# A change to a kernel

A Trainium2 kernel in raw Bass. Each change is traced through the code before it is run; then its result is given, and at the end why.

## The kernel

This version passes the check below. Parts that the changes do not touch are left out, as marked.

~~~python
from contextlib import ExitStack
import concourse.bass as bass
from concourse import mybir
F32 = mybir.dt.float32
F32R = mybir.dt.float32r
BF16 = mybir.dt.bfloat16
I32 = mybir.dt.int32
U32 = mybir.dt.uint32
ACT = mybir.ActivationFunctionType
ALU = mybir.AluOpType
AX = mybir.AxisListType
P = 128
B = 4
L = 512
# ... lines 15 to 23 left out
NS = 16
DR = 16
# ... lines 26 to 34 left out
    def sb(self, name, shape, dt=F32):
        return self.ctx.enter_context(self.nc.sbuf_tensor(f"{self.name}_{name}", shape, dt))
# ... lines 37 to 78 left out
def low_part(eng, dst, src, high):
    return eng.tensor_tensor(dst, src, high.bitcast(F32), ALU.subtract)
def layer_norm(nc, g, name, zT, rms_weight=None, z_dram=None, router=None):
    with Stage(nc, name) as st:
# ... lines 83 to 103 left out
        with st.block() as block:
            @block.sync
            def _(sp):
                if rms:
                    sp.dma_start(w_sb[:], rms_weight.rearrange("(a n) -> a n", a=1).broadcast_to([P, D])).then_inc(consts_in, 16)
# ... lines 109 to 158 left out
            def _(act):
# ... lines 160 to 166 left out
                for r in range(NG):
                    with act.Fori(r * 2, r * 2 + 2) as i:
                        for s in range(2):
                            act.wait_ge(turned[s], i + 2)
                            act.activation(zT[:, :, ds((i * 2 + s) * P, P)],
                                           psT[:, s, :].rearrange("p (k n) -> p k n", k=KD), ACT.Copy).then_inc(taken[s], 1)
# ... lines 173 to 179 left out
            def _(pe):
                if router:
                    pe.wait_ge(router.router_in, router.LOADS * 16 + 1)
                for t in range(NT):
                    pe.wait_ge(z_ready, t + 2)
                    pe.wait_ge(taken[t % 2], t // 2 + 1)
                    for k in range(KD):
                        last = pe.transpose(psT[:, t % 2, k * P:(k + 1) * P], z[:, t, k * P:(k + 1) * P], g.ident[:])
                    last.then_inc(turned[t % 2], 1)
                    if router and t % Q == 0 and t:
                        router.logits.rows_of(pe, t // Q - 1, zT, taken, router.wg)
                    if router and t % Q == 1 and t > 2 * Q:
                        router.logits.turn_back(pe, t // Q - 2)
                if router:
                    router.logits.turn_back(pe, NG - 2)
                    router.logits.rows_of(pe, NG - 1, zT, taken, router.wg)
# ... lines 196 to 204 left out
class Logits:
# ... lines 206 to 213 left out
    def rows_of(self, pe, r, zT, taken, wg):
# ... lines 215 to 220 left out
    def copy_rows(self, act, r):
# ... lines 222 to 224 left out
        act.activation(self.rows[:, r % 2, :], self.psL[:], ACT.Copy).then_inc(self.rows_copied, 1)
    def turn_back(self, pe, r):
        E = self.E
        pe.wait_ge(self.rows_copied, r + 2)
        for j in range(Q):
            t = r * Q + j
            at = t % self.per * E
            pe.transpose(self.psR[:, t // self.per, at:at + E], self.rows[:, r % 2, j * P:(j + 1) * P],
                         self.g.ident[0:E, 0:E]).then_inc(self.done, 1)
class Router:
# ... lines 235 to 243 left out
    def allocate(self, st):
# ... lines 245 to 264 left out
        self.before = st.sb("before", [P, E])
# ... lines 266 to 271 left out
        self.psC = st.ps("psC", [P, R, E])
# ... lines 273 to 306 left out
    def count(self, pe, r):
        R, E = self.TILES, self.E
        pe.wait_ge(self.mask_ready, r + 2)
        pe.matmul(self.psC[:], self.g.earlier[:], self.mask[:], start=True, stop=False, skip_group_check=True)
        for tile in range(R - 1):
            later = R - 1 - tile
            pe.matmul(self.psC[:, tile + 1:R, :], self.g.ones[:], self.mask[:, tile, :].unsqueeze(1).broadcast_to([P, later, E]),
                      start=False, stop=False, skip_group_check=True)
        pe.matmul(self.psC[:], self.g.ones[:], self.before[:].unsqueeze(1).broadcast_to([P, R, E]),
# ... lines 316 to 333 left out
    def on_act(self, act):
        K, R = self.K, self.TILES
        for r in range(self.GROUPS):
# ... lines 337 to 340 left out
            act.activation(self.token_of[:, r, :, 0, :], self.onehot[:], ACT.Copy, scale=self.lane[:])
            for j in range(R):
                ks = slice(j * K, (j + 1) * K)
                last = act.activation(self.token_of[:, r, ks, 1, :], self.onehot[:, ks, :], ACT.Copy, scale=float((r * R + j) * P))
            last.then_inc(self.tokens_ready, 1)
    def place_at(self, eng, dst, n):
        return eng.tensor_scalar(dst, self.places[:], self.place[:, n // self.PER, n % self.PER:n % self.PER + 1], None, ALU.is_equal)
# ... lines 348 to 354 left out
    def choose(self, dve, own, r):
        E, K, C, R, g = self.E, self.K, self.C, self.TILES, self.g
        tiles = slice(r * R, (r + 1) * R)
# ... lines 358 to 360 left out
        spread = lambda ap, n: ap.unsqueeze(2).broadcast_to([P, R, n])
# ... lines 362 to 382 left out
        dve.tensor_tensor(self.onehot[:], self.iota[:].unsqueeze(1).broadcast_to([P, R * K, E]),
                          v(0).rearrange("p j k -> p (j k)").unsqueeze(2).broadcast_to([P, R * K, E]), ALU.is_equal).then_inc(self.onehot_ready, 1)
# ... lines 385 to 389 left out
        for j in range(R):
            own.step(dve.tensor_tensor(self.masked[:, j * K:(j + 1) * K, :], self.onehot[:, j * K:(j + 1) * K, :],
                                       self.psC[:, j, :].unsqueeze(1).broadcast_to([P, K, E]), ALU.mult))
# ... lines 393 to 424 left out
                pool.wait_ge(self.entered, place_in_sequence(n - self.RING) + 2)
            self.place_at(pool, self.at_pool[:, n % self.RING, :], n).then_inc(self.at_pool_ready, 1)
def mixer(nc, g, name, w, x_rows=None, x_in=None):
    ET = D // P
    SLOTS = 5
    STEPS = B * NS
# ... lines 431 to 450 stand in the diff
        bc_rows = st.sb("bc_rows", [P, 4, 2, L])
        bn6 = st.sb("bn6", [P, NT, 6])
        mv = st.sb("mv", [P, NT, 2])
        std = st.sb("std", [P, NT])
        eps = st.sb("eps", [P, 1])
        psY = st.ps("psY", [P, ET, L])
        psD = st.ps("psD", [P, 2, L])
        psC = st.ps("psC", [P, L])
        psA = st.ps("psA", [P, L])
        rows = nc.dram_tensor(f"{name}_rows_of_bc", (B, NS, 2, L), F32).ap()
        weights_in = st.sem("weights_in")
# ... lines 462 to 470 left out
        picks_ready = st.sem("picks_ready")
        item_made = st.sem("item_made")
        item_read = st.sem("item_read")
        u_ready = st.sem("u_ready")
        c_split = st.sem("c_split")
# ... lines 476 to 485 left out
        driven = st.sem("driven")
        decayed = st.sem("decayed")
        scanned = st.sem("scanned")
        c_made = st.sem("c_made")
        weighted = st.sem("weighted")
        pool_weighted = st.sem("pool_weighted")
# ... lines 492 to 510 left out
        def bank(b, et):
            return psA[:] if b else psY[:, et, :]
        with st.block() as block:
            @block.sync
            def _(sp):
# ... lines 516 to 519 left out
                def store_rows(b):
                    sp.wait_ge(item_read, dbl(b) + 2)
                    take_wait(sp, sp_tick)
                    for half in range(2):
                        sp.dma_start(rows[b, :, half, :], x_dbl[DR + half * NS:DR + (half + 1) * NS, :]).then_inc(rows_stored, 16)
                def load_row(b, n):
                    s = b * NS + n
                    if s >= 4:
                        sp.wait_ge(pool_weighted, s - 4 + 2)
                        take_wait(sp, sp_tick)
# ... lines 530 to 536 stand in the diff
                store_rows(0)
                for b in range(B):
                    if b < B - 1:
                        sp.wait_ge(item_made, projected(b, ET - 1) + 2)
                        take_wait(sp, sp_tick)
                        load_context(b + 1)
                    sp.wait_ge(rows_stored, 32 * b + 33)
                    take_wait(sp, sp_tick)
                    for n in range(NS):
# ... lines 546 to 548 left out
            @block.gpsimd
            def _(pool):
                def weigh_last(s):
                    pool.wait_ge(scanned, (s + 1) * ET + 1)
                    row = h[:, s % SLOTS, ET - 1, :]
                    pool.tensor_tensor(row, row, bc_rows[:, s % 4, 1, :], ALU.mult).then_inc(pool_weighted, 1)
# ... lines 555 to 561 stand in the diff
                        if s >= SLOTS:
                            pool.wait_ge(summed, s - SLOTS + 2)
                        for r in range(2):
                            if n == 0:
                                pool.wait_ge(du_ready, 2 * b + r + 2)
                            ets = slice(r * 2, r * 2 + 2)
                            pool.tensor_tensor(h[:, s % SLOTS, ets, :], du[:, b % 2, ets, :],
                                               bc_rows[:, n % 4, 0, :].unsqueeze(1).broadcast_to([P, 2, L]), ALU.mult).then_inc(driven, 1)
                        if s > 1:
# ... lines 571 to 577 stand in the diff
            def _(pe):
                def project(b, et):
                    if b:
                        pe.wait_ge(item_read, projected(b, et) + 1)
                    for k in range(KC):
                        last = pe.matmul(bank(b, et), w_in[:, k, et * P:(et + 1) * P], ctxT[:, k, :], start=(k == 0), stop=(k == KC - 1))
                    last.then_inc(item_made, 1)
                def convolve(b, et):
                    pe.wait_ge(item_read, (convolved(b, et) if b else projected(0, et) + 1) + 1)
                    for tap in range(4):
                        last = pe.matmul(bank(b, et), diag[:, tap, et, :], xpad[:, et, tap:tap + L], start=(tap == 0), stop=(tap == 3))
                    last.then_inc(item_made, 1)
                def project_steps(b):
# ... lines 591 to 597 stand in the diff
                    pe.matmul(bank(b, et), w_dt[:, et * P:(et + 1) * P], x_dbl[0:DR, :], start=True, stop=True).then_inc(item_made, 1)
                def turn_output(b, lt):
                    if lt == 0:
                        pe.wait_ge(y_gated, b + 2)
                    last_batch = b == B - 1
                    if not last_batch:
                        pe.wait_ge(item_read, turned(b, lt) + 1)
                    dst = psY[:, lt, :] if last_batch else psA[:]
                    for et in range(ET):
                        last = pe.transpose(dst[:, et * P:(et + 1) * P], gate[:, et, lt * P:(lt + 1) * P], g.ident[:])
                    last.then_inc(item_made, 1)
# ... lines 609 to 616 stand in the diff
                        if et == ET - 1:
                            pe.wait_ge(pool_weighted, s + 2)
                        last = pe.matmul(psY[:, et, :], g.ident[:], h[:, s % SLOTS, et, :], start=False, stop=(n == NS - 1),
                                         skip_group_check=True)
                    if ets[-1] == ET - 1:
                        last.then_inc(summed, 1)
                def skip_path(b):
                    if b:
                        pe.wait_ge(y_gated, b + 1)
                    else:
                        pe.wait_ge(item_read, widened(0, ET - 1) + 2)
                    for et in range(ET):
                        pe.matmul(psY[:, et, :], diag[:, 4, et, :], u[:, et, :], start=True, stop=False, skip_group_check=True)
                pe.wait_ge(w_in_ready, 17)
                pe.wait_ge(ctx_in, 17)
                for et in range(ET):
                    project(0, et)
# ... lines 634 to 644 stand in the diff
                    for m in range(NS):
                        s = b * NS + m
                        pe.wait_ge(weighted, s + 2)
                        if s + 1 < STEPS:
                            spread_c((s + 1) // NS, (s + 1) % NS)
                        if m == 0:
# ... lines 651 to 675 left out
            def _(act):
                def pad(b, et):
                    act.wait_ge(item_made, projected(b, et) + 2)
                    act.activation(xpad[:, et, 3:3 + L], bank(b, et), ACT.Copy).then_inc(item_read, 1)
                def biased(b, et):
                    act.wait_ge(item_made, convolved(b, et) + 2)
                    act.wait_ge(du_ready, 2 * b + 1)
                    act.activation(u[:, et, :], bank(b, et), ACT.Identity, bias=cols[:, et, 4:5]).then_inc(item_read, 1)
                def silu(b):
                    act.wait_ge(item_read, convolved(b, ET - 1) + 2)
# ... lines 686 to 692 left out
                        last = act.activation(gate[:, et, :], g.x[:, t, :], ACT.Silu, bias=g.shift[:, t:t + 1], scale=g.rstd[:, t:t + 1])
                    last.then_inc(gate_ready, 1)
                def copy_steps(b):
                    act.wait_ge(item_made, dbl(b) + 2)
                    if b:
                        act.wait_ge(rows_stored, 32 * b + 1)
# ... lines 699 to 706 stand in the diff
                        act.wait_ge(delta_ready, b + 1)
                    act.activation(du[:, b % 2, et, :], bank(b, et), ACT.Relu, bias=cols[:, et, 5:6])
                    act.activation(delta[:, b % 2, et, :], bank(b, et), ACT.Abs, bias=cols[:, et, 5:6]).then_inc(item_read, 1)
                def exponential(b, r):
                    ets = slice(r * 2, r * 2 + 2)
                    act.wait_ge(item_read, widened(b, r * 2 + 1) + 2)
# ... lines 713 to 716 left out
                def decays(b, n, ets):
                    for et in ets:
                        k = (b * NS + n) * ET + et
# ... lines 720 to 723 left out
                act.activation(A[:], cols[:, :, 7:7 + NS], ACT.Exp).then_inc(a_exp, 1)
# ... lines 725 to 738 left out
                for b in range(B):
                    more = b < B - 1
                    for n in range(NS):
# ... lines 742 to 770 left out
            def _(dve):
# ... lines 772 to 774 left out
                def softplus(b):
# ... lines 776 to 786 left out
                    for r in range(2):
                        ets = slice(r * 2, r * 2 + 2)
                        dve.tensor_tensor(flat(du[:, b % 2, ets, :]), flat(delta[:, b % 2, ets, :]), flat(u[:, ets, :]), ALU.mult).then_inc(du_ready, 1)
                def gate_output(b):
                    dve.wait_ge(summed, (b + 1) * NS + 1)
                    dve.wait_ge(gate_ready, b + 2)
                    dve.tensor_tensor(flat(gate[:]), flat(psY[:]), flat(gate[:]), ALU.mult).then_inc(y_gated, 1)
                def add_output(b, lt):
                    dve.wait_ge(item_made, turned(b, lt) + 2)
                    x_tile = g.x[:, b * LT + lt, :]
                    src = psY[:, lt, :] if b == B - 1 else psA[:]
                    dve.tensor_tensor(x_tile, x_tile, src, ALU.add).then_inc(item_read, 1)
                def scan(b, n, ets):
                    s = b * NS + n
                    for et in ets:
                        dve.wait_ge(driven, 2 * s + et // 2 + 2)
                        dve.wait_ge(decayed, s * ET + et + 2)
                        row = h[:, s % SLOTS, et, :]
                        dve.tensor_tensor_scan(row, psD[:, et % 2, :], row, 0.0, ALU.mult, ALU.add).then_inc(scanned, 1)
                def weigh(s):
                    dve.wait_ge(scanned, (s + 1) * ET + 1)
                    dve.wait_ge(c_made, s + 2)
# ... lines 809 to 814 stand in the diff
                    for et in range(ET):
                        dve.tensor_scalar(diag[:, tap, et, :], g.ident[:], cols[:, et, col:col + 1], None, ALU.mult).then_inc(own_dve, 1)
# ... lines 817 to 824 stand in the diff
                    dve.bn_stats(bn6[:, t, :], g.x[:, t, :]).then_inc(stats, 1)
                dve.wait_ge(stats, NT + 2)
                for t in range(NT):
                    dve.bn_aggr(mv[:, t, :], bn6[:, t, :]).then_inc(stats, 1)
                dve.wait_ge(stats, 2 * NT + 2)
# ... lines 830 to 836 left out
                for b in range(B):
                    for n in range(NS):
                        s = b * NS + n
# ... lines 840 to 856 left out
def experts_wide(nc, g, name, E, C, F, w13, w2):
    CT, FT = C // P, F // P
    with Stage(nc, name) as st:
# ... lines 860 to 899 left out
        with st.block() as block:
# ... lines 901 to 942 left out
            def turns(eng, first, body):
                first()
# ... lines 945 to 950 left out
            def _(pe):
                def product(dst, stationary, moving, first, last):
                    (a_high, a_low), (b_high, b_low) = stationary, moving
                    pe.matmul(dst, a_high, b_high, start=first, stop=False)
                    pe.matmul(dst, a_high, b_low, start=False, stop=False)
                    return pe.matmul(dst, a_low, b_high, start=False, stop=last)
                def turn(e, s, ks):
                    pe.wait_ge(gathered[s], (e + 2 - s) * 8 * CT)
                    for k in ks:
                        pe.wait_ge(xT_split, e * KD + (k if k else 1))
                        for j in range(CT):
                            last = pe.transpose(psT[:, k % 2, j * P:(j + 1) * P], xg[:, s, j, k * P:(k + 1) * P], g.ident[:])
                        last.then_inc(turned, 1)
                def multiply_down(e, j, f):
# ... lines 965 to 967 left out
                    rows = slice(j * P, (j + 1) * P)
# ... lines 969 to 972 left out
                def body(e, s, more):
                    pe.wait_ge(wa_split, e + 2)
                    pe.wait_ge(h_ready, e * FT + 1)
                    for f in range(FT):
                        for half in range(2):
                            units = slice((half * FT + f) * P, (half * FT + f + 1) * P)
# ... lines 979 to 998 left out
            def _(act):
                def wa_part(e, s):
                    act.wait_ge(wa_in, e * 16 + 16 + 1)
                    act.activation(wa_high[:, s, :, :], wa[:], ACT.Copy).then_inc(wa_high_ready, 1)
                def take(e, ks):
                    for k in ks:
                        act.wait_ge(turned, e * KD + k + 2)
                        act.activation(xT_high[:, k, :], psT[:, k % 2, :], ACT.Copy).then_inc(xT_high_ready, 1)
                def first():
                    wa_part(0, 0)
                    take(0, range(KD))
                def body(e, s, more):
# ... lines 1011 to 1014 left out
                    act.activation(wb_high[:], wb[:], ACT.Copy).then_inc(wb_high_ready, 1)
                    for f in range(FT):
# ... lines 1017 to 1022 left out
                        act.activation(h_high[:, f, :], hidden[:, f, :], ACT.Copy).then_inc(h_high_ready, 1)
                    if more:
                        take(e + 1, range(1, KD))
                turns(act, first, body)
            @block.vector
            def _(dve):
                def rest(dst, src, high):
                    return dve.tensor_tensor(dst, src, high.bitcast(F32), ALU.subtract)
# ... lines 1031 to 1037 left out
                def first():
# ... lines 1039 to 1060 left out
                turns(dve, first, body)
# ... lines 1062 to 1091 left out
def experts_narrow(nc, g, name, E, C, F, w_gate, w_up, w_down):
    FH, R = F // 2, 4
    with Stage(nc, name) as st:
# ... lines 1095 to 1140 left out
        with st.block() as block:
            @block.sync
            def _(sp):
                def load(i, s):
                    e = i * R + s
                    for half, src in enumerate((w_gate, w_up)):
                        sp.dma_start(wa[:, s, half, :, :].rearrange("p k n -> p (k n)"),
                                     src[ds(e, 1), :, :].rearrange("e (p k) n -> p (e k n)", p=P)).then_inc(w_in[s], 16)
# ... lines 1149 to 1180 left out
            def _(pe):
                def turn_rows(i, s):
# ... lines 1183 to 1186 left out
                    for k in range(KD):
                        last = pe.transpose(psT[:, s % 2, k * P:(k + 1) * P], xg[:, s % R, :].rearrange("t (p k) -> t k p", k=KD)[:, k, :], g.ident[:])
# ... lines 1189 to 1197 left out
                def body(i, s):
# ... lines 1199 to 1212 left out
                    for f in range(2):
                        last = pe.transpose(psH[0:FH, f * P:(f + 1) * P], hid[:, f * FH:(f + 1) * FH], g.ident[:])
                    last.then_inc(hid_turned, 1)
                pe.wait_ge(idx_cast, 2)
                pe.transpose(psH[:, 0:E], idx_f[:], g.ident[0:E, 0:E]).then_inc(idx_turned, 1)
# ... lines 1218 to 1221 left out
            def _(act):
                def take_rows(i, s):
# ... lines 1224 to 1227 left out
                    act.activation(xgT[:, s % 2, :, :].rearrange("p k n -> p (k n)"), psT[:, s % 2, :], ACT.Copy).then_inc(xgT_ready, 1)
# ... lines 1229 to 1260 left out
def combine_and_shared_expert(nc, g, name, slots, K, zT, F, w_gate, w_up, w_down):
# ... lines 1262 to 1264 left out
    with Stage(nc, name) as st:
# ... lines 1266 to 1287 left out
        with st.block() as block:
            @block.sync
            def _(sp):
                for dst, src in ((wg, w_gate), (wu, w_up), (wd, w_down)):
                    sp.dma_start(dst[:], channels_first(src)).then_inc(w_in, 16)
# ... lines 1293 to 1372 left out
class SoftRouter:
# ... lines 1374 to 1398 left out
    def load(self, sp):
        sp.dma_start(self.wg[:], self.gateT).then_inc(self.router_in, 16)
        sp.dma_start(self.bias_sb[:], self.bias.rearrange("(a n) -> a n", a=1).broadcast_to([P, self.E])).then_inc(self.router_in, 16)
# ... lines 1402 to 1419 left out
    def choose(self, dve, own, i, s):
        E, n, r = self.E, self.n, i * 2 + s
        lg, top = self.scores, self.best
        spread = lambda ap: ap.unsqueeze(2).broadcast_to([P, Q, E])
        dve.wait_ge(self.logits.done, r * Q + Q + 1)
        own.link(dve.tensor_tensor(lg[:], self.logits.psR[:, ds(r, 1), 0:Q * E].rearrange("p a (j e) -> p (a j) e", j=Q),
                                   self.bias_sb[:].unsqueeze(1).broadcast_to([P, Q, E]), ALU.add))
# ... lines 1427 to 1435 left out
        own.link(dve.tensor_tensor(self.onehot[:], self.iota[:].unsqueeze(1).broadcast_to([P, Q * n, E]),
                                   self.which_f[:].rearrange("p j k -> p (j k)").unsqueeze(2).broadcast_to([P, Q * n, E]), ALU.is_equal))
# ... lines 1438 to 1447 left out
def soft_experts(nc, g, name, zT, N, F, w_gate, b_gate, w_up, b_up, w_down, b_down, s_up, sb_up, s_down, sb_down, nf4):
# ... lines 1449 to 1451 left out
    with Stage(nc, name) as st:
# ... lines 1453 to 1496 left out
        with st.block() as block:
            @block.sync
            def _(sp):
                for dst, src in ((cols_s[:], sb_up), (cols[:, 0, :, :], b_gate), (cols[:, 1, :, :], b_up)):
                    sp.dma_start(dst, src).then_inc(consts_in, 16)
# ... lines 1502 to 1506 left out
            def _(pool):
                def load_shared(w, src):
                    pool.dma_start(raw[:], channels_first(src)).then_inc(w_in, 16)
                def load_wa(e):
                    pool.wait_ge(w_ready, wa_chunks(e) + 1)
                    take_wait(pool, pool_tick)
                    for half, src in enumerate((w_gate, w_up)):
                        pool.dma_start(raw[:, :, half * F:(half + 1) * F], src[e].rearrange("(k p) n -> p k n", p=P)).then_inc(w_in, 16)
# ... lines 1515 to 1518 left out
                def rest_wa(s, ks, high):
                    for k in ks:
                        pool.wait_ge(w_high_ready, high + 1)
                        low_part(pool, wa_low[:, s, k, :], raw[:, k, :], wa_high[:, s, k, :]).then_inc(w_ready, 1)
                def rest_wd(e):
                    for k in range(FT):
                        pool.wait_ge(w_high_ready, 3 + 2 * e + 2)
                        low_part(pool, wd_low[:, k, :], raw[:, k, :], wd_high[:, k, :]).then_inc(w_ready, 1)
                def rest_h(n, slot, ring):
                    pool.wait_ge(h_high_ready, n + 2)
                    low_part(pool, h_low[:, slot, :], hidden[:, ring, :], h_high[:, slot, :]).then_inc(h_split, 1)
# ... lines 1530 to 1556 left out
            def _(pe):
# ... lines 1558 to 1561 left out
                for i in range(NG):
# ... lines 1563 to 1565 left out
                    for f in range(ST):
                        if i:
                            pe.wait_ge(silu_done, (i - 1) * ST + f + 2)
                        for k in range(KD):
                            units = slice(f * P, (f + 1) * P)
# ... lines 1571 to 1575 left out
                    for j in range(GT):
                        last = pe.transpose(psW[0:8, j * P:(j + 1) * P], w8[:, i * GT + j, :], g.ident[:])
# ... lines 1578 to 1582 left out
                    for j in range(GT):
                        n = i * GT + j
                        rows = slice(j * P, (j + 1) * P)
# ... lines 1586 to 1595 left out
                def gate_up(u, f):
# ... lines 1597 to 1603 left out
                    for half in range(2):
                        units = slice(half * F + f * P, half * F + (f + 1) * P)
# ... lines 1606 to 1609 left out
                def multiply_down(u):
# ... lines 1611 to 1613 left out
                    for j in range(GT):
                        n = NT + u * GT + j
                        rows = slice(j * P, (j + 1) * P)
# ... lines 1617 to 1635 left out
            def _(act):
                def high_z(i):
                    act.activation(z_high[:, :, i * G:(i + 1) * G], zT[:, :, i * G:(i + 1) * G], ACT.Copy).then_inc(z_high_ready, 1)
                def high_shared(s):
                    act.wait_ge(w_in, s * 16 + 16)
                    act.activation(wa_high[:, s, :, :], raw[:], ACT.Copy).then_inc(w_high_ready, 1)
                def high_wa(e):
# ... lines 1643 to 1649 left out
                    act.activation(wa_high[:, e % 2, :, :], raw[:], ACT.Copy).then_inc(w_high_ready, 1)
                def high_wd(e):
# ... lines 1652 to 1654 left out
                    act.activation(wd_high[:], raw[:, 0:FT, :], ACT.Copy).then_inc(w_high_ready, 1)
                def high_h(n, slot, ring):
                    act.activation(h_high[:, slot, :], hidden[:, ring, :], ACT.Copy).then_inc(h_high_ready, 1)
# ... lines 1658 to 1663 left out
                for i in range(NG):
# ... lines 1665 to 1675 left out
                    act.activation(wT[:], psW[0:8, :], ACT.Copy).then_inc(wT_ready, 1)
# ... lines 1677 to 1696 left out
            def _(dve):
# ... lines 1698 to 1701 left out
                for i in range(NG):
                    dve.wait_ge(z_high_ready, i + 2)
                    low_part(dve, z_low[:, :, i * G:(i + 1) * G], zT[:, :, i * G:(i + 1) * G],
# ... lines 1705 to 1737 left out
def feature_attention(nc, g, name, zT, wqT, bq, wkT, bk):
    MT = L // P
    with Stage(nc, name) as st:
# ... lines 1741 to 1775 left out
        with st.block() as block:
            @block.sync
            def _(sp):
                for dst, src in ((ctxT[:], g.ctxT), (wq[:], wqT), (wk[:], wkT), (bias[:, 0:1], bq.rearrange("(n a) -> n a", a=1)),
                                 (bias[:, 1:2], bk.rearrange("(n a) -> n a", a=1))):
                    sp.dma_start(dst, src).then_inc(w_in, 16)
            @block.tensor
            def _(pe):
# ... lines 1784 to 1794 left out
                def turn(b):
                    pe.wait_ge(att_ready, (b + 1) * MT + 1)
                    for k in range(MT):
                        pe.wait_ge(attT_ready, (b * MT + k - 1 if k else b * MT) + 1)
                        for j in range(MT):
                            last = pe.transpose(psT[:, k % 2, j * P:(j + 1) * P], att[:, j, k * P:(k + 1) * P], g.ident[:])
# ... lines 1801 to 1811 left out
            def _(act):
# ... lines 1813 to 1822 left out
                def turn(b):
                    for k in range(MT):
                        act.wait_ge(turned, b * MT + k + 2)
                        act.wait_ge(mixed, b * LT + 1)
                        act.activation(attT[:, k, :], psT[:, k % 2, :], ACT.Copy).then_inc(attT_ready, 1)
# ... lines 1828 to 1852 left out
def split_product(pe, dst, stationary, moving, first, last):
    (a_high, a_low), (b_high, b_low) = stationary, moving
    pe.matmul(dst, a_high, b_high, start=first, stop=False)
    pe.matmul(dst, a_high, b_low, start=False, stop=False)
    return pe.matmul(dst, a_low, b_high, start=False, stop=last)
# ... lines 1858 to 1860 left out
def combine_and_context_keys(nc, g, name, slots, K, wk, wv, gq, gk):
    U = GX * NT
    SCALE = P ** -0.5
    with Stage(nc, name) as st:
# ... lines 1865 to 1904 left out
        with st.block() as block:
            @block.sync
            def _(sp):
                def load_w(hg):
                    for n, src in enumerate((wk, wv)):
                        sp.dma_start(w[:, n, :, :], src[:, :, hg * D:(hg + 1) * D]).then_inc(w_in, 16)
                load_w(0)
                sp.dma_start(ctx[:], g.ctxT).then_inc(ctx_in, 16)
                for n, src in enumerate((gq, gk)):
                    sp.dma_start(gains[:, n:n + 1], src.rearrange("(n a) -> n a", a=1)).then_inc(gains_in, 16)
# ... lines 1915 to 1930 left out
            def _(pe):
                def project(u):
# ... lines 1933 to 1937 left out
                    cols = slice(t * P, (t + 1) * P)
                    for n, (dst, sem) in enumerate(((psK, k_done), (psV, v_done))):
                        if u > 1:
                            pe.wait_ge(v_ready if n else keys_ready, u)
                        for k in range(KC):
                            last = split_product(pe, dst[:, u % 2, :], (ctx_high[:, k, cols], ctx_low[:, k, cols]),
                                                 (w_high[:, hg % 2, n, k, :], w_low[:, hg % 2, n, k, :]), k == 0, k == KC - 1)
                        last.then_inc(sem, 1)
                def turn(u):
# ... lines 1947 to 1949 left out
                    for h in range(HG):
                        last = pe.transpose(psT[:, u % 2, h * P:(h + 1) * P], keys[:, u % 2, h * P:(h + 1) * P], g.ident[:])
# ... lines 1952 to 1958 left out
            def _(act):
# ... lines 1960 to 1964 left out
                def values(u):
# ... lines 1966 to 1969 left out
                    act.activation(v[:, n % 2, :, j, :], psV[:, u % 2, :].rearrange("p (h d) -> p h d", h=HG), ACT.Copy).then_inc(v_ready, 1)
# ... lines 1971 to 1976 left out
                def take(u):
# ... lines 1978 to 1981 left out
                    act.activation(kT[:, n % 2, :, j * P:(j + 1) * P], psT[:, u % 2, :].rearrange("p (h t) -> p h t", h=HG),
                                   ACT.Copy, scale=gain[:]).then_inc(kT_ready, 1)
                def high_w(hg):
# ... lines 1985 to 1987 left out
                    act.activation(w_high[:, hg % 2, :, :, :], w[:], ACT.Copy).then_inc(w_high_ready, 1)
                high_w(0)
                act.wait_ge(ctx_in, 17)
                for b in range(B):
                    act.activation(ctx_high[:, :, b * L:(b + 1) * L], ctx[:, :, b * L:(b + 1) * L], ACT.Copy).then_inc(ctx_high_ready, 1)
# ... lines 1993 to 2004 left out
            def _(dve):
                own = Own(dve, own_dve)
                def low_w(hg):
                    dve.wait_ge(w_high_ready, hg + 2)
                    low_part(dve, w_low[:, hg % 2, :, :, :], w[:], w_high[:, hg % 2, :, :, :]).then_inc(w_ready, 1)
# ... lines 2010 to 2023 left out
                for b in range(B):
                    dve.wait_ge(ctx_high_ready, b + 2)
                    low_part(dve, ctx_low[:, :, b * L:(b + 1) * L], ctx[:, :, b * L:(b + 1) * L],
# ... lines 2027 to 2031 left out
                for u in range(U):
# ... lines 2033 to 2038 left out
                    dve.tensor_tensor(keys[:, u % 2, :].rearrange("p (h d) -> p h d", h=HG),
                                      psK[:, u % 2, :].rearrange("p (h d) -> p h d", h=HG),
                                      rk[:, u % 2, :].unsqueeze(2).broadcast_to([P, HG, P]), ALU.mult).then_inc(keys_ready, 1)
# ... lines 2042 to 2046 left out
def cross_attention(nc, g, name, zT, w_q, w_o):
    J, M = LT, B * HX
    with Stage(nc, name) as st:
# ... lines 2050 to 2117 left out
        with st.block() as block:
# ... lines 2119 to 2254 left out
            def _(act):
# ... lines 2256 to 2266 left out
                def take_q(q):
                    i = q % HG
                    act.wait_ge(q_turned, q + 2)
                    act.activation(qT_high[:, q // HG % 2, :, i * P:(i + 1) * P], psQ[:].rearrange("p (h l) -> p h l", h=HG),
                                   ACT.Copy).then_inc(qT_high_ready, 1)
# ... lines 2272 to 2275 left out
                def take(m, k):
                    act.wait_ge(turned, m * J + k + 2)
                    act.activation(pT_high[:, k, :], psT[:, k % 2, :], ACT.Copy).then_inc(pT_high_ready, 1)
                def take_o(m):
                    act.wait_ge(mixed, m + 2)
                    act.activation(o_high[:], psO[:], ACT.Copy).then_inc(o_high_ready, 1)
                for G in range(2):
                    act.wait_ge(wq_first[G], 17)
                    act.activation(wq[:, G, 0, :, :], prob[:, G, :, :], ACT.Copy).then_inc(wq_high_ready, KD)
# ... lines 2285 to 2316 left out
            def _(dve):
                dve.memset(eps[:], 1e-5).then_inc(eps_set, 1)
                for G in range(2):
                    dve.wait_ge(wq_high_ready, (G + 1) * KD + 1)
                    low_part(dve, wq[:, G, 1, :, :], prob[:, G, :, :], wq[:, G, 0, :, :]).then_inc(wq_ready, KD)
# ... lines 2322 to 2324 left out
                def scale_q(q):
                    dve.wait_ge(rq_ready, q + 2)
                    dve.tensor_tensor(queries[:].rearrange("p (h d) -> p h d", h=HG), psQ[:].rearrange("p (h d) -> p h d", h=HG),
                                      rq[:, q % 2, :].unsqueeze(2).broadcast_to([P, HG, P]), ALU.mult).then_inc(queries_ready, 1)
                def take_q(q):
# ... lines 2330 to 2332 left out
                    low_part(dve, qT_low[cut], psQ[:].rearrange("p (h l) -> p h l", h=HG), qT_high[cut]).then_inc(qT_ready, 1)
# ... lines 2334 to 2339 left out
                def take(m, k):
                    dve.wait_ge(pT_high_ready, m * J + k + 2)
                    low_part(dve, pT_low[:, k, :], psT[:, k % 2, :], pT_high[:, k, :]).then_inc(pT_ready, 1)
                def take_o(m):
                    dve.wait_ge(o_high_ready, m + 2)
                    low_part(dve, o_low[:], psO[:], o_high[:]).then_inc(o_ready, 1)
# ... lines 2346 to 2394 left out
            def _(pool):
                def split_k(m):
# ... lines 2397 to 2401 left out
                    low_part(pool, k_low[:, m % 2, :], k_raw[:], k_high[:, m % 2, :]).then_inc(k_ready, 1)
                def split_v(m):
# ... lines 2404 to 2408 left out
                    low_part(pool, v_low[:, m % 2, :, :], v_raw[:], v_high[:, m % 2, :, :]).then_inc(v_ready, 1)
                def split_z(q):
# ... lines 2411 to 2416 left out
                    low_part(pool, z_low[:], tile, z_high[:]).then_inc(z_ready, 1)
                def split_wq(n):
# ... lines 2419 to 2425 left out
                    low_part(pool, wq[:, G % 2, 1, k, :], wq_raw[:], wq[:, G % 2, 0, k, :]).then_inc(wq_ready, 1)
                def split_wo(m):
# ... lines 2428 to 2432 left out
                    low_part(pool, wo[:, m % 2, 1, :], wo_raw[:], wo[:, m % 2, 0, :]).then_inc(wo_ready, 1)
# ... lines 2434 to 2601 left out
def turn_weights(nc, g, name, values, groups):
    NW, _, N = values.shape
    R = N // (4 * P)
    with Stage(nc, name) as st:
# ... lines 2606 to 2610 left out
        with st.block() as block:
# ... lines 2612 to 2626 left out
            def copy_out(eng, parity, copy):
                for i in range(parity, NW * R, 2):
                    eng.wait_ge(turned, i + 2)
                    dst = groups[i // R](v[:, i // R, :], i % R)[1]
                    copy(dst, psT[:, i % 4, 0:4 * P].rearrange("p (q n) -> p q n", q=4)).then_inc(copied[parity], 1)
# ... lines 2632 to 2637 left out
def nf4_feed_forward(nc, g, name, zT, w1T, w2T, w3T, F):
    FT, G = F // P, 512
    GT = G // P
    with Stage(nc, name) as st:
# ... lines 2642 to 2660 left out
        with st.block() as block:
# ... lines 2662 to 2693 left out
            def _(act):
                def split(r, s):
                    act.activation(z_high[:, s, :, :], of_tokens(r), ACT.Copy).then_inc(z_high_ready, 1)
                with act.Fori(0, T // G // 2) as i:
                    act.wait_ge(gated, i * 4 * FT + 1)
                    split(i * 2, 0)
                    for s in range(2):
                        for f in range(FT):
# ... lines 2702 to 2709 left out
                            act.activation(h_high[:, p, :], hidden[:, p, :], ACT.Copy).then_inc(h_high_ready, 1)
# ... lines 2711 to 2738 left out
def program(nc, a, out, stages=None):
    g = Globals()
    with ExitStack() as ctx:
        def sb(name, shape, dt=F32):
            return ctx.enter_context(nc.sbuf_tensor(name, shape, dt))
# ... lines 2744 to 2747 left out
        g.ident, g.ones, g.earlier = (sb(n, [P, P]) for n in ("ident", "ones", "earlier"))
# ... lines 2749 to 2760 left out
        with Stage(nc, "start") as st:
            made = st.sem("made")
            with st.block() as block:
                @block.gpsimd
                def _(pool):
                    pool.memset(g.ident[:], 0.0).then_inc(made, 1)
# ... lines 2767 to 2777 left out
        if 1 in run:
            w = a["L0_ffn"]
            with nc.sbuf_tensor("zT1", [P, KD, T], F32) as zT:
# ... lines 2781 to 2786 left out
        if 3 in run:
            w = a["L1_ffn"]
            with nc.sbuf_tensor("zT3", [P, KD, T], F32) as zT:
# ... lines 2790 to 2793 left out
        if 4 in run:
            w = a["L2_xattn"]
            with nc.sbuf_tensor("zT4", [P, KD, T], F32) as zT:
                layer_norm(nc, g, "n4", zT=zT)
                feature_attention(nc, g, "a4", zT, w["WqT"], w["bq"], w["WkT"], w["bk"])
        if 5 in run:
            w = a["L2_ffn"]
            with nc.sbuf_tensor("zT5", [P, KD, T], F32) as zT:
# ... lines 2802 to 2806 left out
        if 6 in run:
            with nc.sbuf_tensor("zT6", [P, KD, T], F32) as zT:
                layer_norm(nc, g, "n6", zT=zT)
                cross_attention(nc, g, "a6", zT, channels_first(w["Wq"]), w["Wo"])
        if 7 in run:
# ... lines 2812 to 2814 left out
            with (nc.sbuf_tensor("w1T", [P, KD, F], F32R) as w1T, nc.sbuf_tensor("w2T", [P, KD, F], F32R) as w2T,
# ... lines 2816 to 2822 left out
                with nc.sbuf_tensor("zT7", [P, KD, T], F32) as zT:
# ... lines 2824 to 2883 left out
~~~

## The check

Each version is built for the chip and then run in the instruction-level simulator with its race detector on. The run must end, and the outputs must be finite and agree with the reference within bounds. A version can fail by a data race, a semaphore race, a deadlock, NaN or inf, wrong values, a read of memory that it has not written, or a refusal by the build. The simulator fills memory that was never written with NaN and refuses most reads of bytes that still belong to an earlier tile. The race detector takes semaphore waits and drains, with what follows from them, as order. Queue order serves between TensorE's matmuls and transposes, except in the row-tile case below; on another engine it does not order a compute instruction's write after an earlier compute instruction's read, whatever the distance. It also counts as data races, when nothing orders them, two engines on one PSUM bank and 32-partition quadrant, reads included; two matmuls from different row tiles of one tiling mode into one bank and quadrant; and two Pool instructions in which different Q7 cores both read or both write the same 16 partitions, the cores being counted from each operand's start partition. A wait on an engine's compute instruction covers its earlier compute instructions. Most reads of SBUF or PSUM bytes last written under another tensor's name are refused, padding included.

## Change 1, to the kernel above

~~~diff
--- before.py
+++ after.py
@@ -431,20 +431,20 @@
     with Stage(nc, name) as st:
         ctxT = st.sb("ctxT", [P, KC, L])
         w_in = st.sb("w_in", [P, KC, D])
-        w_x = st.sb("w_x", [P, ET, DR + 2 * NS])
+        ROWS, LOW = DR + 2 * NS, 64
+        w_x = st.sb("w_x", [P, ET, LOW + ROWS])
         w_dt = st.sb("w_dt", [DR, D])
         cols = st.sb("cols", [P, ET, 7 + NS])
         A = st.sb("A", [P, ET, NS])
         diag = st.sb("diag", [P, 5, ET, P])
-        pick = st.sb("pick", [DR + 2 * NS, NS, P], F32R)
+        pick = st.sb("pick", [LOW + ROWS, NS, P], F32R)
         xpad = st.sb("xpad", [P, ET, L + 3])
         u = st.sb("u", [P, ET, L])
         delta = st.sb("delta", [P, 2, ET, L])
         du = st.sb("du", [P, 2, ET, L])
         gate = st.sb("gate", [P, ET, L])
-        x_dbl = st.sb("x_dbl", [DR + 2 * NS, L])
-        c_high = st.sb("c_high", [DR + 2 * NS, 2, L], F32R)
-        c_low = st.sb("c_low", [DR + 2 * NS, 2, L], F32R)
+        x_dbl = st.sb("x_dbl", [LOW + ROWS, L])
+        c_parts = st.sb("c_parts", [LOW + ROWS, 2, L], F32R)
         soft = st.sb("soft", [P, ET, L])
         tail = st.sb("tail", [P, ET, L])
         h = st.sb("h", [P, SLOTS, ET, L])
@@ -530,7 +530,7 @@
                     sp.dma_start(bc_rows[:, n % 4, :, :].rearrange("p a l -> p (a l)"),
                                  rows[b, n:n + 1, :, :].rearrange("n a l -> n (a l)").broadcast_to([P, 2 * L])).then_inc(bc_in[n % 4], 16)
                 load_context(0)
-                for dst, src in ((w_x[:], w["x_projT"]), (w_dt[:], w["dt_projT"])):
+                for dst, src in ((w_x[:, :, 0:ROWS], w["x_projT"]), (w_x[:, :, LOW:], w["x_projT"]), (w_dt[:], w["dt_projT"])):
                     sp.dma_start(dst, src).then_inc(weights_in, 16)
                 if x_in is not None:
                     sp.dma_start(g.x[:], x_rows).then_inc(x_in, 16)
@@ -555,7 +555,8 @@
                 for b in range(B):
                     if b == 0:
                         pool.wait_ge(item_read, dbl(0) + 2)
-                        low_part(pool, c_low[:, 0, :], x_dbl[:], c_high[:, 0, :]).then_inc(c_split, 1)
+                        low_part(pool, c_parts[LOW:, 0, :], x_dbl[LOW:, :], c_parts[LOW:, 0, :]).then_inc(c_split, 1)
+                        pool.wait_ge(c_split, 2)
                     for n in range(NS):
                         s = b * NS + n
                         pool.wait_ge(bc_in[n % 4], (b * 4 + n // 4) * 16 + 17)
@@ -571,7 +572,10 @@
                             weigh_last(s - 2)
                         if n == 13 and b < B - 1:
                             pool.wait_ge(item_read, dbl(b + 1) + 2)
-                            low_part(pool, c_low[:, (b + 1) % 2, :], x_dbl[:], c_high[:, (b + 1) % 2, :]).then_inc(c_split, 1)
+                            pool.wait_ge(driven, 2 * s + 3)
+                            pool.wait_ge(pool_weighted, s)
+                            low_part(pool, c_parts[LOW:, (b + 1) % 2, :], x_dbl[LOW:, :], c_parts[LOW:, (b + 1) % 2, :]).then_inc(c_split, 1)
+                            pool.wait_ge(c_split, b + 3)
                 for s in (STEPS - 2, STEPS - 1):
                     weigh_last(s)
             @block.tensor
@@ -591,7 +595,7 @@
                     pe.wait_ge(item_read, dbl(b) + 1)
                     pe.wait_ge(u_ready, b + 2)
                     for et in range(ET):
-                        last = pe.matmul(psA[0:DR + 2 * NS, :], w_x[:, et, :], u[:, et, :], start=(et == 0), stop=(et == ET - 1))
+                        last = pe.matmul(psA[0:LOW + ROWS, :], w_x[:, et, :], u[:, et, :], start=(et == 0), stop=(et == ET - 1))
                     last.then_inc(item_made, 1)
                 def widen_steps(b, et):
                     pe.wait_ge(item_read, (widened(b, et) if b else dbl(0) + 1) + 1)
@@ -609,8 +613,7 @@
                 def spread_c(b, n):
                     if n == 0:
                         pe.wait_ge(c_split, b + 2)
-                    pe.matmul(psC[:], pick[:, n, :], c_high[:, b % 2, :], start=True, stop=False)
-                    pe.matmul(psC[:], pick[:, n, :], c_low[:, b % 2, :], start=False, stop=True).then_inc(c_made, 1)
+                    pe.matmul(psC[:], pick[:, n, :], c_parts[:, b % 2, :], start=True, stop=True).then_inc(c_made, 1)
                 def add_up(b, n, ets):
                     s = b * NS + n
                     for et in ets:
@@ -634,11 +637,11 @@
                 pe.wait_ge(own_dve, 5 * ET + 2)
                 for et in range(ET):
                     convolve(0, et)
-                pe.wait_ge(weights_in, 33)
+                pe.wait_ge(weights_in, 49)
                 project_steps(0)
                 for et in range(ET):
                     widen_steps(0, et)
-                pe.wait_ge(picks_ready, 2)
+                pe.wait_ge(picks_ready, 3)
                 spread_c(0, 0)
                 for b in range(B):
                     more = b < B - 1
@@ -699,8 +702,8 @@
                         act.wait_ge(c_split, b + 1)
                     if b > 1:
                         act.wait_ge(c_made, (b - 1) * NS + 1)
-                    act.activation(c_high[:, b % 2, :], psA[0:DR + 2 * NS, :], ACT.Copy)
-                    act.activation(x_dbl[:], psA[0:DR + 2 * NS, :], ACT.Copy).then_inc(item_read, 1)
+                    act.activation(c_parts[:, b % 2, :], psA[0:LOW + ROWS, :], ACT.Copy)
+                    act.activation(x_dbl[:], psA[0:LOW + ROWS, :], ACT.Copy).then_inc(item_read, 1)
                 def widened_parts(b, et):
                     act.wait_ge(item_made, widened(b, et) + 2)
                     if et == 0:
@@ -809,6 +812,7 @@
                     ets = slice(0, ET - 1)
                     dve.tensor_tensor(h[:, s % SLOTS, ets, :], h[:, s % SLOTS, ets, :], psC[:].unsqueeze(1).broadcast_to([P, ET - 1, L]),
                                       ALU.mult).then_inc(weighted, 1)
+                dve.memset(w_x[:, :, ROWS:LOW], 0.0)
                 dve.memset(xpad[:, :, 0:3], 0.0).then_inc(own_dve, 1)
                 dve.wait_ge(cols_in, 17)
                 for tap, col in enumerate((0, 1, 2, 3, 6)):
@@ -817,8 +821,9 @@
                 dve.wait_ge(a_exp, 2)
                 dve.tensor_scalar(A[:], A[:], -1.0, None, ALU.mult).then_inc(own_dve, 1)
                 dve.memset(eps[:], LN_EPS).then_inc(stats, 1)
-                dve.tensor_copy(pick[:], g.ident[0:DR + 2 * NS, DR + NS:DR + 2 * NS].unsqueeze(2)
-                                .broadcast_to([DR + 2 * NS, NS, P])).then_inc(picks_ready, 1)
+                for rows_of, first in ((slice(0, LOW), DR + NS), (slice(LOW, LOW + ROWS), LOW + DR + NS)):
+                    dve.tensor_copy(pick[rows_of], g.ident[rows_of, first:first + NS].unsqueeze(2)
+                                    .broadcast_to([rows_of.stop - rows_of.start, NS, P])).then_inc(picks_ready, 1)
                 if x_in is not None:
                     dve.wait_ge(x_in, 16)
                 for t in range(NT):
~~~

### Trace

1. Hunks in order.
- Allocation: `w_x` becomes [128, 4, 112], `pick` [112, 16, 128] and `x_dbl` [112, 512]; `c_parts` [112, 2, 512] F32R replaces `c_high` and `c_low`. `ROWS` = 48, `LOW` = 64.
- SP: `w_x` loads twice, into columns 0:48 and 64:112, so there are three DMAs on `weights_in`.
- Pool, `b == 0`: `low_part` works in place on `c_parts[64:, 0]`, then waits on `c_split`.
- Pool, `n == 13`: two waits come before the in-place `low_part` and one after.
- PE `project_steps`: the output is `psA[0:112]`.
- PE `spread_c`: one matmul replaces two.
- PE waits: `weights_in` 49, `picks_ready` 3.
- ACT: both copies take 112 partitions.
- DVE: a memset of `w_x[:, :, 48:64]`, and two copies into `pick`.

2. Space per partition. `w_x` grows from 768 to 1,792 bytes. The two 4,096-byte C tensors become one. `pick` and `x_dbl` grow only in partitions. The net change is 3,072 bytes less, so space cannot fail here.

3. Is every byte of `w_x` written before PE reads it? The DMAs write columns 0:48 and 64:112, and the memset writes 48:64, disjoint from both. The three loads raise `weights_in` from 1 to 49, and `pe.wait_ge(weights_in, 49)` needs all three in full. The memset carries no increment, but the next DVE instruction, `dve.memset(xpad[:, :, 0:3], 0.0).then_inc(own_dve, 1)`, does. PE waits for `own_dve` at 5·4+2 = 22, that is 21 increments: the `xpad` memset plus 20 diagonals. A wait on an engine's compute instruction covers its earlier compute instructions, and `project_steps(0)` comes after that wait. The source has to be [128, 4, 48], which it was when it filled the old `w_x` whole.

4. Could the wider `psA[0:112]` collide in quadrants 2 and 3? It stays in one bank with N = 512. The other visible users of `psA`, `bank(b, et)` for b > 0, `turn_output` and `add_output`, already take all 128 partitions under the same `item_read` and `item_made` counts. `project_steps` keeps `pe.wait_ge(item_read, dbl(b) + 1)`, and ACT reads only after `act.wait_ge(item_made, dbl(b) + 2)`. Rows 48:64 come out as 0 from the zero weights, and rows 64:112 repeat 0:48. ACT reads no partition past 111.

5. The `pick` values. The first copy takes `ident[0:64, 32:48]`, giving 1 at row 32+n for column n. The second takes `ident[64:112, 96:112]`, giving 1 at row 96+n. Both shapes match [64, 16, 128] and [48, 16, 128], and input and output start on the same partition in each copy. All 112 rows are written. Two increments raise `picks_ready` from 1 to 3, which PE awaits.

6. Does one matmul still compute C? Row 32+n of `c_parts` holds the rounded value. Row 96+n holds `x_dbl[96+n]` minus its own rounded value, rounded again. The contraction over 112 rows adds exactly those two, and every other row meets 0 with a finite operand. The rows come from identical weight columns, so the rounded values should agree; if the last bit of the product differed at a rounding boundary the error would be one step of F32R, a small risk. Both writers store as F32R, as they did for the old tensors. K = 112 and M = 128 form one matmul into the `psC` bank, with `start=True, stop=True` and a single `c_made` increment per step as before.

7. Is the in-place Pool operation ordered against ACT and PE? ACT writes `c_parts`, then `x_dbl` with `item_read`; Pool waits for `dbl(b)+2`, which covers both. PE waits for `c_split` at b+2, which Pool raises after its write, so the ACT write to rows 0:64 is ordered too. Pool reads and writes the same addresses elementwise, so overlap is exact.

8. Reuse of a half of `c_parts`. Batch 2 returns to half 0. ACT first waits for `c_made` at (2−1)·16+1 = 17, meaning all 16 spreads of batch 0 are complete. Pool's write for batch 2 follows ACT's through `item_read`. For batch 3 the wait is 33, covering half 1 likewise. `x_dbl` is overwritten after `c_split` at b+1, so the previous low part has been read, and after `rows_stored` 32b+1.

9. Starting at partition 64 changes the Pool cores: counted from the operand's start, core 0 takes 64:80 here, while ordinary 128-partition operations give those to core 4. The Trainium skill warns that consecutive Pool instructions are no barrier between Q7 cores and asks for a wait on the producer's semaphore. Are neighbours on both sides closed?
- At b = 0, `low_part` is the first Pool instruction in this block. It raises `c_split` to 2, and `pool.wait_ge(c_split, 2)` precedes the first product.
- At b = 0, n = 13, s = 13: 14 steps have made 28 `driven` increments, value 29 = 2·13+3. `weigh_last(0)` to `weigh_last(11)` make 12, value 13 = s. Both waits need the very last of each kind.
- At b = 2, s = 45: `driven` is 1+92 = 93 = 2·45+3, and `pool_weighted` is 1+44 = 45.
- Afterwards `c_split` must reach b+3: 3, 4, 5 for b = 0, 1, 2, exactly the counts after each low part.
So both sides are closed at every trip.

10. Could the new waits deadlock? Each counts a Pool instruction already issued earlier, whose own waits precede it in the queue; none depends on a later Pool instruction. Only Pool increments those three semaphores in the printed lines, so no other increment can meet them early.

11. Remaining uses. `store_rows` takes `x_dbl[16:48]` and `widen_steps` takes `x_dbl[0:16]`, both in the first copy. Start partition 64 with 48 rows agrees across all three Pool operands, all in SBUF.

12. Weighing. No fault stands. The riskiest new access is the Pool operation at partitions 64:112 beside full-width Pool operations, closed by `pool.wait_ge(driven, 2 * s + 3)`, `pool.wait_ge(pool_weighted, s)` and `pool.wait_ge(c_split, b + 3)`. The remaining doubt is rounding agreement between duplicate rows and unseen lines. The forecast is a pass.

Verdict before the run: it passes the check (chance of passing: 88 in 100).

### Result

The version passed the check.

## Why change 1 passed

A near version failed with a data race:

~~~text
RaceCondition: Serialization hazard (Pool instruction with Q7 core 0 reading SBUF partitions 64-79 then Pool instruction with Q7 core 4 reading SBUF partitions 64-79): the earlier instruction is Pool instruction #12 and engine Pool is only synchronized with Pool instructions through #10 when the current instruction issues; two Q7 cores both reading, or both writing, the same 16 SBUF partitions at the same time can corrupt data and hang the Pool engine (seen on trn2 hardware). Make the Pool engine wait for the earlier instruction's completion before it issues the current one.
Earlier instruction:
[cut]
~~~

From that version to this one:

~~~diff
--- before.py
+++ after.py
@@ -557,4 +557,5 @@
                         pool.wait_ge(item_read, dbl(0) + 2)
                         low_part(pool, c_parts[LOW:, 0, :], x_dbl[LOW:, :], c_parts[LOW:, 0, :]).then_inc(c_split, 1)
+                        pool.wait_ge(c_split, 2)
                     for n in range(NS):
                         s = b * NS + n
@@ -572,5 +573,8 @@
                         if n == 13 and b < B - 1:
                             pool.wait_ge(item_read, dbl(b + 1) + 2)
+                            pool.wait_ge(driven, 2 * s + 3)
+                            pool.wait_ge(pool_weighted, s)
                             low_part(pool, c_parts[LOW:, (b + 1) % 2, :], x_dbl[LOW:, :], c_parts[LOW:, (b + 1) % 2, :]).then_inc(c_split, 1)
+                            pool.wait_ge(c_split, b + 3)
                 for s in (STEPS - 2, STEPS - 1):
                     weigh_last(s)
~~~

The riskiest place is the low part moved to partitions 64:112. Counted from its start, core 0 takes 64-79, while the neighbouring products over all 128 partitions give 64-79 to core 4. The rule is the message's: two Q7 cores both reading, or both writing, the same 16 partitions need the earlier instruction's completion awaited. The Trainium skill adds that consecutive Pool instructions are no barrier between cores.

The near version's message names core 0 on 64-79 first, then core 4, so the pair is likely a low part and a following product. With instruction #12 and a queue synchronized only through #10, it is likely the first low part, the one under `b == 0`; the pair itself is cut. `pool.wait_ge(c_split, 2)` now holds the first product until that low part completes.

At `n == 13` both sides are closed. `pool.wait_ge(driven, 2 * s + 3)` is 29 at s = 13, the starting value 1 plus all 28 products; `pool.wait_ge(pool_weighted, s)` is 13, after 12 `weigh_last` calls. `pool.wait_ge(c_split, b + 3)` then covers the low part. A version lacking only these later waits was not run. The simulator pass settles nothing about the chip.

The trace in hindsight. The forecast was right. Step 9 decided it: it found the shifted core map and checked the waits on both sides; its counts recompute as 29 and 13 at s = 13, 93 and 45 at s = 45, and `c_split` 3, 4, 5.



Step 3 inferred the shape of `w["x_projT"]`, which is not printed, and step 4 spoke only of visible users of `psA`. The pass closes step 12's doubt about rounding agreement between the duplicate rows, within the check's bounds in the simulator only, and its doubt about unseen lines as far as this check goes.

To carry over. When a Pool compute instruction's operands move to another start partition, recount the cores from that start, and check that waits on completion or an explicit drain separate it from the Pool neighbours before and after wherever it and they both read, or both write, the same 16 partitions from different cores.
